# A change to a kernel

A Trainium2 kernel in raw Bass. Each change is traced through the code before it is run; then its result is given, and at the end why.

## The inputs

From the reference program:

~~~python
kernel_name = 'mk_seq_preln_d1_jaxref_r8_c86fb0'
~~~

The reference program's inputs, by name, type and shape:

~~~text
L0_attn_x: float32 [2, 1024, 512]
L0_attn_w_q: float32 [512, 512]
L0_attn_w_k: float32 [512, 128]
L0_attn_w_v: float32 [512, 128]
L0_attn_w_o: float32 [512, 512]
L0_ffn_gate_w: float32 [1376, 512]
L0_ffn_up_w: float32 [1376, 512]
L0_ffn_down_w: float32 [512, 1376]
L0_ffn_gate_a: float32 [16, 512]
L0_ffn_gate_b: float32 [1376, 16]
L0_ffn_up_a: float32 [16, 512]
L0_ffn_up_b: float32 [1376, 16]
L0_ffn_down_a: float32 [16, 1376]
L0_ffn_down_b: float32 [512, 16]
~~~

## The kernel

This version passes the check below. Parts that the changes do not touch are left out, as marked.

~~~python
from contextlib import ExitStack
import concourse.bass as bass
from concourse import mybir
ALU = mybir.AluOpType
ACT = mybir.ActivationFunctionType
F32 = mybir.dt.float32
F32R = mybir.dt.float32r
BF16 = mybir.dt.bfloat16
AX_X = mybir.AxisListType.X
P = 128
BATCH, SEQ, D = 2, 1024, 512
HEADS, KV_HEADS = 32, 8
HD = D // HEADS
KVD = HD * KV_HEADS
FH = 1376
# ... lines 16 to 18 left out
DT = D // P
CHUNK = 512
CHUNKS = BATCH * SEQ // CHUNK
CT = CHUNK // P
HT = -(-FH // P)
GU = DT * FH
WCOLS = 2 * GU + HT * D
PAIRS = BATCH * HEADS // 2
KT = SEQ // P
STEPS = PAIRS * KT
# ... lines 29 to 34 stand in the diff
STD_STEP = 30
T_STEP = 5
PARTS = 3
Q_PARTS = (0, 0, 1, 0, 1, 2)
K_PARTS = (0, 1, 0, 2, 1, 0)
QROWS = HD * len(Q_PARTS)
KROWS = QROWS + PARTS
SBANK = (4, 5, 6, 4)
PVBANK = 7
PIECE = WCOLS // PAIRS
LORA_A_COLS = 2 * D + HT * P
LORA_B_COLS = 2 * FH + D
EVENTS = PAIRS * (MAXUNITS + 1)
def events_before(i, r):
    units = 2 * (r + LEAD)
    if isinstance(i, int) and i == TURNS - 1:
        units = min(units, TURN * 2)
    return units + max(0, r // KT + 1 + (r % KT > T_STEP))
def build(nc, x, w_q, w_k, w_v, w_o, w_ffn, lora_a, lora_b, qs, ks, os_, rs, x2s, out):
    ctx = ExitStack()
    with ctx:
        def sem(name):
            return ctx.enter_context(nc.semaphore(name))
# ... lines 58 to 60 left out
        cursor = [base]
        def region(start):
            cursor[0] = start
        def at(name, shape, dt):
            size = 1
            for n in shape[1:]:
                size *= n
            nbytes = size * (2 if dt == BF16 else 4)
            t = nc.alloc_sbuf_tensor_at(name, shape, dt, offset=cursor[0])
            cursor[0] += -(-nbytes // 32) * 32
            return t
# ... lines 72 to 74 left out
        R2 = cursor[0]
        w_hi = at("w_hi", [P, WCOLS], F32R)
        R3 = cursor[0]
        region(R1)
        w_sum = at("w_sum", [P, WCOLS], F32)
        region(R1)
        w_raw = at("w_raw", [P, DT, 2 * D + 2 * KVD], F32)
        la_raw = at("la_raw", [P, LORA_A_COLS], F32)
        lb_raw = at("lb_raw", [P, LORA_B_COLS], F32)
# ... lines 84 to 91 stand in the diff
        assert cursor[0] <= R3
        region(R3)
        wo_hi = at("wo_hi", [P, DT, D], F32R)
        wo_lo = at("wo_lo", [P, DT, D], F32R)
# ... lines 96 to 102 left out
        sums = at("sums", [P, 8 * 2 * CHUNK // P], F32)
        R4 = cursor[0]
        v_all = at("v_all", [P, BATCH * KV_HEADS * KT * HD], F32)
        RQ = cursor[0]
        qaug = [at(f"qaug{i}", [P, 2, SEQ], BF16) for i in range(2)]
        kaug = [at("kaug0", [P, SEQ], BF16)]
        v_cur = [at("v_cur0", [P, KT, 32], F32)]
        stage = [at(f"stage{i}", [P, PIECE], F32) for i in range(2)]
        cursor[0] = R4 + 4 * (2 * DT * CHUNK + CT * D)
        qaug += [at(f"qaug{i}", [P, 2, SEQ], BF16) for i in range(2, 4)]
        kaug += [at("kaug1", [P, SEQ], BF16)]
        v_cur += [at("v_cur1", [P, KT, 32], F32)]
# ... lines 115 to 120 stand in the diff
        mparts = [at(f"mparts{i}", [P, P], BF16) for i in range(2)]
        mturned = [at(f"mturned{i}", [PARTS * MAXUNITS, P], BF16) for i in range(2)]
        region(RP)
# ... lines 124 to 130 stand in the diff
        region(R4)
        oh = at("oh", [P, DT, CHUNK], F32R)
        ol = at("ol", [P, DT, CHUNK], F32R)
        xz = at("xz", [P, CT, D], F32)
        z2h = at("z2h", [P, DT, CHUNK], F32R)
        z2l = at("z2l", [P, DT, CHUNK], F32R)
        act = [at(f"act{i}", [P, CHUNK], F32) for i in range(2)]
        hh = [at(f"hh{i}", [P, CHUNK], F32R) for i in range(2)]
        hl = [at(f"hl{i}", [P, CHUNK], F32R) for i in range(2)]
        x2 = [at(f"x2_{i}", [P, D], F32) for i in range(CT)]
        psum = ctx.enter_context(nc.psum_tensor("psum", [P, 8 * 512], F32))
        bank = [psum[:, 512 * i:512 * (i + 1)] for i in range(8)]
# ... lines 143 to 148 stand in the diff
        s_ones = sem("ones_set")
        s_whi = sem("proj_weights_hi")
        s_wlo = sem("proj_weights_lo")
        s_wo = sem("wo_split")
        s_la = sem("lora_split")
        s_st = sem("ln_stats")
        s_mv = sem("ln_mean_var")
        s_sd = sem("ln_std")
# ... lines 157 to 159 left out
        s_zh = sem("z_hi")
        s_zl = sem("z_lo")
        s_proj = sem("projected")
        s_q1 = sem("part1")
        s_res = sem("part1_rest")
        s_q2 = sem("part2")
        s_q3 = sem("part3")
        s_vev = sem("v_kept")
        s_qst = [sem(f"qk_stored{i}") for i in range(2)]
        s_lp = sem("lora_product")
        s_lev = [sem("lora_kept_act"), sem("lora_kept_dve")]
# ... lines 171 to 179 left out
        s_mred = sem("max_reduced")
        s_pp = sem("max_split_steps")
# ... lines 182 to 214 left out
        lora_tiles = []
        for which in range(2):
            for d in range(DT):
                for c0 in range(0, FH, 512):
                    n = min(512, FH - c0)
                    lora_tiles.append((which * D + d * P, which * FH + c0, n, which * GU + d * FH + c0))
        for h in range(HT):
            lora_tiles.append((2 * D + h * P, 2 * FH, D, 2 * GU + h * D))
# ... lines 223 to 226 left out
        def down_w(w, h, n):
            return w[0:n, 2 * GU + h * D:2 * GU + (h + 1) * D]
# ... lines 229 to 231 left out
            + [("G", 8, 0), ("G", 9, 1), ("G", 10, 0), ("T", 0, 1), ("T", 1, 0)]
        LAST_USES = [u for u in USES if u[0] == "G"]
        PER = len(USES)
# ... lines 235 to 240 stand in the diff
        def hidden_read(engine, c, h):
            if h == 0:
                if not isinstance(c, int) or c > 0:
# ... lines 244 to 247 left out
        def _(sp):
            def load_x(c, j):
                if c:
                    sp.wait_ge(s_z, CT * (c - 1) + j + 1)
                t = CT * c + j
                sp.dma_start(xin[:, j, :], x[t * P:(t + 1) * P, :]).then_inc(s_x[j], 16)
            for j in range(CT):
                load_x(0, j)
            sp.dma_start(w_raw[:, :, 0:D], w_q.rearrange("(t p) n -> p t n", p=P)).then_inc(s_w, 16)
# ... lines 257 to 278 stand in the diff
                    sp.dma_start(qaug[r % 4][HD * s:HD * (s + 1), :, :],
                                 qs[part, bass.ds(row, 2 * HD), :].rearrange("(h d) n -> d h n", d=HD))\
                      .then_inc(s_q[r % 4], 16)
            def load_k(i, r):
                row = (2 * i + r) * HD
# ... lines 284 to 289 stand in the diff
            def place_max(i, r):
                last = isinstance(i, int) and 4 * i + r == PAIRS - 1
                sp.wait_ge(s_mred, EVENTS if last else 68 * i + 17 * r + 21)
                for part in range(PARTS):
                    sp.dma_start(qaug[r % 4][QROWS + part:QROWS + part + 1, :, :],
                                 mturned[r % 2][MAXUNITS * part:MAXUNITS * (part + 1), :])\
                      .then_inc(s_mrow[r % 2], 16)
            def store_o(i, r):
                sp.wait_ge(s_ev, 4 * i + r + 1)
# ... lines 299 to 307 stand in the diff
            place_max(0, 0)
            sum_rows = os_.rearrange("(r k) n -> r k n", k=32)
            o_rows = os_.rearrange("(g h r) n -> g h r n", h=2, r=32)
# ... lines 311 to 320 left out
            def load_o(c):
# ... lines 322 to 326 left out
                for kk in range(DT):
                    g = b * HEADS + kk * 8
                    sp.dma_start(o_in[:, kk, :], o_rows[g:g + 8, h, 0:HD, :]).then_inc(s_oc[kk], 16)
                    sp.dma_start(den[:, kk, :], inv_rows[g:g + 8, h:h + 1, :].broadcast_to((8, HD, CHUNK)))\
                      .then_inc(s_oc[kk], 16)
            def load_xz(c):
                if c:
                    sp.wait_ge(s_full, use_index(c - 1, 0))
                sp.dma_start(xz[:, :, :], x[c * CHUNK:(c + 1) * CHUNK, :].rearrange("(j p) n -> p j n", p=P))\
# ... lines 336 to 339 left out
            def turn(i, last):
                first = isinstance(i, int) and i == 0
                for r in range(4):
# ... lines 343 to 347 left out
                    if not last:
                        sp.wait_ge(s_score, 4 * KT * (4 * i + r + 1))
                        load_q(i, r + 4)
                        if r % 2:
                            load_k(i, r // 2 + 2)
# ... lines 353 to 357 left out
                    if r == 3 and not first:
# ... lines 359 to 363 left out
                    if r == 0 and not first:
                        load_sums(i - 1)
                    if r == 2 and not first:
                        store_inverted(i - 1)
            turn(0, False)
            with sp.Fori(1, TURNS - 1) as i:
# ... lines 370 to 374 left out
            def load_x2(c):
                if c == 0:
                    sp.wait_ge(s_x2st, 16)
                for j in range(CT):
                    if c:
                        sp.wait_ge(s_out[j], 16 * c)
                    sp.dma_start(x2[j][:, :], x2s[c, :, j * D:(j + 1) * D]).then_inc(s_x2l[j], 16)
            for c in range(CHUNKS):
                load_x2(c)
                if c + 1 < CHUNKS:
# ... lines 385 to 391 left out
                    t = CT * c + j
                    sp.dma_start(out[t * P:(t + 1) * P, :], x2[j][:, :]).then_inc(s_out[j], 16)
            for j in range(CT):
# ... lines 395 to 402 stand in the diff
            pool.wait_ge(s_const, 3)
# ... lines 404 to 414 stand in the diff
                step = 4 * n
                parts = [mparts[par][:, MAXUNITS * k:MAXUNITS * (k + 1)] for k in range(PARTS)]
                if not isinstance(i, int) or n > 0:
                    pool.wait_ge(s_wadd, n)
                if not isinstance(i, int) or n > 1:
# ... lines 420 to 422 left out
                pool.tensor_tensor(parts[0], negmax[par][:, :], ones[:, :], ALU.mult).then_inc(s_pp, 1)
                pool.wait_ge(s_pp, step + 1)
                pool.tensor_tensor(mres[:, 0, :], negmax[par][:, :], parts[0], ALU.subtract).then_inc(s_pp, 1)
                pool.wait_ge(s_pp, step + 2)
                pool.tensor_tensor(parts[1], mres[:, 0, :], ones[:, :], ALU.mult).then_inc(s_pp, 1)
                pool.wait_ge(s_pp, step + 3)
                pool.tensor_tensor(mres[:, 1, :], mres[:, 0, :], parts[1], ALU.subtract).then_inc(s_pp, 1)
                pool.wait_ge(s_pp, step + 4)
                pool.tensor_tensor(parts[2], mres[:, 1, :], ones[:, :], ALU.mult).then_inc(s_split, 1)
            def place_v(i, r):
                if not isinstance(i, int) or i > 0 or r >= 2:
                    pool.wait_ge(s_pv, 2 * KT * (2 * i + r - 1))
                pool.tensor_copy(v_cur[r % 2][:, :, 0:HD],
                                 v_all[:, bass.ds((2 * i + r) * KT * HD, KT * HD)]
                                 .rearrange("p (k d) -> p k d", d=HD)).then_inc(s_v, 1)
            def add_lora(n, par, staged):
                cols = bass.ds(n * PIECE, PIECE)
                pool.wait_ge(s_stage[par], staged)
                pool.tensor_tensor(w_sum[:, cols], w_sum[:, cols], stage[par][:, :], ALU.add)\
                    .then_inc(s_wadd, 1)
            def high_weights(n):
                cols = bass.ds(n * PIECE, PIECE)
                pool.tensor_copy(w_hi[:, cols], w_sum[:, cols]).then_inc(s_wh, 1)
            def low_weights(n):
                cols = bass.ds(n * PIECE, PIECE)
                pool.tensor_tensor(w_lo[:, cols], w_sum[:, cols], w_hi[:, cols], ALU.subtract)\
                    .then_inc(s_wl, 1)
            def prepare_pieces(i, r):
                n = 4 * i + r
                add_lora(n, r % 2, 16 * (2 * i + r // 2 + 1))
                if not isinstance(i, int) or n >= 1:
                    high_weights(n - 1)
# ... lines 455 to 466 stand in the diff
            turn(0)
            with pool.Fori(1, TURNS) as i:
                turn(i)
# ... lines 470 to 475 left out
            def norm_o(c):
                for kk in range(DT):
# ... lines 478 to 480 left out
                    pool.tensor_tensor(ol[:, kk, :], o_in[:, kk, :], oh[:, kk, :], ALU.subtract).then_inc(s_ol, 1)
            with pool.Fori(1, CHUNKS) as c:
                norm_o(c)
        @block.scalar
        def _(a):
# ... lines 486 to 503 stand in the diff
                    if n >= 2:
                        done = 3 * c + m // 2 if m % 2 == 0 else 2 * c + m // 2
                        if done:
                            a.wait_ge(s_qst[m % 2], 16 * done)
# ... lines 508 to 513 stand in the diff
                a.activation(kept[:, b, :, CT * h:CT * (h + 1), :],
                             bank[5].rearrange("p (t k d) -> p k t d", t=CT, k=KV_HEADS), ACT.Copy)\
                    .then_inc(s_vev, 1)
# ... lines 517 to 526 stand in the diff
                if s == 0 and r >= 2:
                    a.wait_ge(s_pv, t - 1)
                a.activation(probs[(r % 2) * 4 + s][:, :], bank[SBANK[s]], ACT.Exp, scale=SCALE)\
                    .then_inc(s_exp, 1)
            def keep_o(i, r):
                a.wait_ge(s_pv, KT * (4 * i + r + 1))
                if not isinstance(i, int) or 2 * i + r // 2 > 0:
                    a.wait_ge(s_od[r % 2], 16 * (2 * i + r // 2))
                a.activation(o_raw[r % 2][:, :], bank[PVBANK], ACT.Copy).then_inc(s_ev, 1)
            def step(i, r):
                for s in range(4):
                    exp_tile(i, r, s)
                    if s == 1 and r % KT == 1 and r >= KT:
                        keep_o(i, r // KT - 1)
            for r in range(TURN + 2):
                step(0, r)
            with a.Fori(1, TURNS - 1) as i:
                for r in range(2, TURN + 2):
                    step(i, r)
            for r in range(2, TURN):
                step(TURNS - 1, r)
                if r == STD_STEP:
                    std_of(0, s_sd2, s_mv2)
            def high_o(c, kk):
                n = DT * c + kk
                a.wait_ge(s_on, n + 1)
                a.activation(oh[:, kk, :], o_in[:, kk, :], ACT.Copy).then_inc(s_oh, 1)
            def turned(c, part, k, i):
                a.wait_ge(s_full, k + 1)
                for q in range(2):
                    a.activation(z2h[:, 2 * part + q, :], slot(i, q), ACT.Copy).then_inc(s_zh2, 1)
            def gate(c, h, k, i):
                n = HT * c + h
                rows = rows_of(h)
                a.wait_ge(s_full, k + 1)
                if not (isinstance(c, int) and c == 0 and h < 2):
                    a.wait_ge(s_hl, n if h == 0 else n - 1)
                a.activation(act[h % 2][0:rows, :], slot(i, 0)[0:rows, :], ACT.Silu).then_inc(s_silu, 1)
                a.wait_ge(s_free, k + 1)
                hidden_read(a, c, h)
                a.activation(hh[h % 2][0:rows, :], act[h % 2][0:rows, :], ACT.Copy).then_inc(s_hh, 1)
# ... lines 568 to 570 left out
            def chunk(c, last):
                k = 0
                for what, n, i in (LAST_USES if last else USES):
                    at_k = use_index(c, k)
                    if what == "G":
# ... lines 576 to 578 left out
                        if not last and n == 9:
                            std_of(c + 1, s_sd2, s_mv2)
# ... lines 581 to 584 left out
            with a.Fori(1, CHUNKS - 1) as c:
                chunk(c, False)
            chunk(CHUNKS - 1, True)
        @block.vector
        def _(v):
            def stats_of(j, src, loaded, count, stat):
                v.wait_ge(loaded, count)
                v.bn_stats(stats[:, j, :], src[:, j, :]).then_inc(stat, 1)
            def rstd_of(c, stds, rstds):
# ... lines 594 to 652 stand in the diff
                    u = 2 * (r + LEAD) + q
                    pair, unit = u // MAXUNITS, u % MAXUNITS
                    if unit == 0 and (pair >= 2 or not isinstance(i, int) or i > 0):
                        v.wait_ge(s_split, 4 * i + pair - 1)
                    v.wait_ge(s_max, 68 * i + e + q + 1)
                    v.tensor_reduce(negmax[pair % 2][:, unit:unit + 1], maxslot[(e + q) % 2], AX_X, ALU.max,
                                    negate=True).then_inc(s_mred, 1)
                if turned:
                    e += units
                    pair = r // KT + 1
                    v.wait_ge(s_max, 68 * i + e + 1)
                    if not isinstance(i, int) or 2 * i + pair // 2 > 0:
                        v.wait_ge(s_mrow[pair % 2], 16 * PARTS * (2 * i + pair // 2))
# ... lines 666 to 678 stand in the diff
                    if r == INVERT_STEP:
                        invert(i - 1)
            for r in range(TURN):
                max_step(TURNS - 1, r, units_in(TURNS - 1, r), r % KT == T_STEP and r < TURN - KT)
                if r == INVERT_STEP:
                    invert(TURNS - 2)
            for kk in range(DT):
# ... lines 686 to 690 left out
                v.tensor_tensor(ol[:, kk, :], o_in[:, kk, :], oh[:, kk, :], ALU.subtract).then_inc(s_ol, 1)
# ... lines 692 to 708 left out
            def norm2(c):
                rstd_of(c, s_sd2, s_rs2)
                v.wait_ge(s_x2st, 16 * (c + 1))
                for j in range(CT):
                    v.tensor_scalar(xz[:, j, :], xz[:, j, :], mv[:, j, 0:1], rstd[:, j:j + 1],
                                    ALU.subtract, ALU.mult).then_inc(s_z2, 1)
            def low_turned(c, part, i):
                for q in range(2):
                    v.wait_ge(s_zh2, DT * c + 2 * part + q + 1)
                    v.tensor_tensor(z2l[:, 2 * part + q, :], slot(i, q), z2h[:, 2 * part + q, :],
                                    ALU.subtract).then_inc((s_zl2, s_free)[q], 1)
            def hidden(c, h, k, i, means):
                n = HT * c + h
                rows = rows_of(h)
# ... lines 723 to 725 left out
                v.tensor_tensor(act[h % 2][0:rows, :], slot(i, 1)[0:rows, :], act[h % 2][0:rows, :],
# ... lines 727 to 731 left out
                v.tensor_tensor(hl[h % 2][0:rows, :], act[h % 2][0:rows, :], hh[h % 2][0:rows, :],
                                ALU.subtract).then_inc(s_hl, 1)
            def add_out(c):
                for j in range(CT):
                    v.wait_ge(s_accr, CT * c + j + 1)
                    v.wait_ge(s_x2l[j], 16 * (c + 1))
                    v.tensor_tensor(x2[j][:, :], bank[j], x2[j][:, :], ALU.add).then_inc(s_acc, 1)
# ... lines 739 to 762 left out
            with v.Fori(1, CHUNKS - 1) as c:
                chunk(c, False)
            chunk(CHUNKS - 1, True)
        @block.tensor
        def _(pe):
            def product(dst, lhs, rhs, first, last):
                n = len(lhs)
                for t, ((lh, ll), (rh, rl)) in enumerate(zip(lhs, rhs)):
                    pe.matmul(dst, lh, rh, start=first and t == 0, stop=False)
                    pe.matmul(dst, ll, rh, start=False, stop=False)
                    ins = pe.matmul(dst, lh, rl, start=False, stop=last and t == n - 1)
                return ins
            def turn_rows(c):
                if not isinstance(c, int) or c > 0:
                    pe.wait_ge(s_zl, DT * c)
                for j in range(CT):
                    pe.wait_ge(s_z, CT * c + j + 1)
                    for d in range(DT):
                        ins = pe.transpose(bank[d][:, j * P:(j + 1) * P], z[:, j, d * P:(d + 1) * P],
# ... lines 782 to 827 stand in the diff
                pair, unit = u // MAXUNITS, u % MAXUNITS
                if unit == 0 and half == 0:
                    pe.wait_ge(s_q[pair % 4], 16 * 6 * (i + pair // 4 + 1))
                    if pair % 2 == 0:
                        pe.wait_ge(s_k[pair // 2 % 2], 16 * 6 * (i + pair // 4 + 1))
                if half == 0 and (not isinstance(i, int) or 68 * i + e >= 2):
                    pe.wait_ge(s_mred, 68 * i + e - 1)
                head, qt = unit // KT, unit % KT
                ins = pe.matmul(maxslot[e % 2][:, half * 512:(half + 1) * 512],
                                qaug[pair % 4][0:QROWS, head, qt * P:(qt + 1) * P],
                                kaug[pair // 2 % 2][0:QROWS, half * 512:(half + 1) * 512],
                                start=True, stop=True)
                if half:
                    ins.then_inc(s_max, 1)
            def turn_max(i, r, units):
                e = events_before(i, r) + units
                pair = r // KT + 1
                pe.wait_ge(s_split, 4 * i + pair + 1)
# ... lines 846 to 851 stand in the diff
                if kt == 0 and s == 0:
                    pe.wait_ge(s_mrow[pair % 2], 16 * PARTS * (2 * i + pair // 2 + 1))
                if s == 3:
                    pe.wait_ge(s_exp, 4 * t + 1)
                elif not isinstance(i, int) or t > 0:
                    pe.wait_ge(s_exp, 4 * t - (0, 2, 1)[s])
                head, half = s // 2, s % 2
                pe.matmul(bank[SBANK[s]], kaug[pair // 2 % 2][0:KROWS, kt * P:(kt + 1) * P],
                          qaug[pair % 4][0:KROWS, head, half * CHUNK:(half + 1) * CHUNK],
                          start=True, stop=True).then_inc(s_score, 1)
            def pv(i, r):
                t = TURN * i + r
                pair, kt = r // KT, r % KT
                pe.wait_ge(s_exp, 4 * t + 4)
                if kt == 0:
                    if not isinstance(i, int) or 4 * i + pair > 0:
                        pe.wait_ge(s_ev, 4 * i + pair)
                    pe.wait_ge(s_v, 2 * i + pair // 2 + 1)
                for s in range(4):
                    ins = pe.matmul(bank[PVBANK][32 * s:32 * s + 32, :], v_cur[pair // 2 % 2][:, kt, :],
                                    probs[(r % 2) * 4 + s][:, :], start=kt == 0, stop=kt == KT - 1,
                                    skip_group_check=True)
                ins.then_inc(s_pv, 1)
            def step(i, r, with_pv=True, units=2, turned=True):
                for s in range(4):
                    score(i, r, s)
                    if units:
                        max_unit(i, r, s // 2, s % 2)
                if with_pv:
# ... lines 881 to 895 stand in the diff
                for r in range(1, TURN + 1):
                    step(i, r)
            def free_wait(c, k):
                pe.wait_ge(s_free, use_index(c, 0) if k == 0 else use_index(c, k) - 1)
            def out_project(c, part, i):
                pe.wait_ge(s_ol, DT * (c + 1))
                for q in range(2):
                    rows = slice((2 * part + q) * P, (2 * part + q + 1) * P)
                    ins = product(slot(i, q), [(oh[:, d, rows], ol[:, d, rows]) for d in range(DT)],
                                  [(wo_hi[:, d, :], wo_lo[:, d, :]) for d in range(DT)], True, True)
                ins.then_inc(s_full, 1)
            def turn_rows2(c, part, i):
                pe.wait_ge(s_z2, CT * (c + 1))
                for q in range(2):
                    for j in range(CT):
                        d = 2 * part + q
                        ins = pe.transpose(slot(i, q)[:, j * P:(j + 1) * P], xz[:, j, d * P:(d + 1) * P],
                                           ident[:, :])
                ins.then_inc(s_full, 1)
            def gate_up(c, h, i):
                n = rows_of(h)
                for q, cols in enumerate((gate_w, up_w)):
                    ins = product(slot(i, q)[0:n, :], [(cols(w_hi, d, h, n), cols(w_lo, d, h, n)) for d in range(DT)],
                                  [(z2h[:, d, :], z2l[:, d, :]) for d in range(DT)], True, True)
                ins.then_inc(s_full, 1)
            def down(c, h):
                n = rows_of(h)
                pe.wait_ge(s_hl, HT * c + h + 1)
                if h == 0 and (not isinstance(c, int) or c > 0):
                    pe.wait_ge(s_acc, CT * c)
                for j in range(CT):
                    rows = slice(j * P, (j + 1) * P)
                    ins = product(bank[j], [(hh[h % 2][0:n, rows], hl[h % 2][0:n, rows])],
                                  [(down_w(w_hi, h, n), down_w(w_lo, h, n))], h == 0, h == HT - 1)
                    if h == HT - 1:
                        ins.then_inc(s_accr, 1)
                    elif j == CT - 1:
                        ins.then_inc(s_down, 1)
            for r in range(1, TURN):
                step(TURNS - 1, r, units=2 if r < TURN - LEAD else 0, turned=r < TURN - KT)
                if r == O_STEPS[0]:
                    pe.wait_ge(s_mred, EVENTS)
                    pe.wait_ge(s_wo, 2)
# ... lines 939 to 944 left out
            pv(TURNS - 1, TURN - 1)
# ... lines 946 to 964 left out
            with pe.Fori(1, CHUNKS - 1) as c:
                chunk(c, False)
            chunk(CHUNKS - 1, True)
def kernel(**inputs):
# ... lines 969 to 979 left out
    arrays = {
        "x": a["x"].reshape(BATCH * SEQ, D),
        "w_q": a["w_q"], "w_k": a["w_k"], "w_v": a["w_v"], "w_o": a["w_o"],
# ... lines 983 to 990 left out
    args += [
        nc.dram_tensor("q_parts", (PARTS, BATCH * D, SEQ), BF16).ap(),
        nc.dram_tensor("k_parts", (PARTS, BATCH * KVD, SEQ), BF16).ap(),
        nc.dram_tensor("o_sums", (PAIRS * P, CHUNK), F32).ap(),
        nc.dram_tensor("inverted_sums", (PAIRS * 4, CHUNK), F32).ap(),
        nc.dram_tensor("x_plus_attention", (CHUNKS, P, CT * D), F32).ap(),
        nc.dram_tensor("out", (BATCH * SEQ, D), F32, kind="ExternalOutput").ap(),
# ... lines 998 to 1001 left out
~~~

## The check

Each version is built for the chip and then run in the instruction-level simulator with its race detector on. The run must end, and the outputs must be finite and agree with the reference within bounds. A version can fail by a data race, a semaphore race, a deadlock, NaN or inf, wrong values, a read of memory that it has not written, or a refusal by the build. The simulator fills memory that was never written with NaN and refuses most reads of bytes that still belong to an earlier tile. The race detector takes semaphore waits and drains, with what follows from them, as order. Queue order serves between TensorE's matmuls and transposes, except in the row-tile case below; on another engine it does not order a compute instruction's write after an earlier compute instruction's read, whatever the distance. It also counts as data races, when nothing orders them, two engines on one PSUM bank and 32-partition quadrant, reads included; two matmuls from different row tiles of one tiling mode into one bank and quadrant; and two Pool instructions in which different Q7 cores both read or both write the same 16 partitions, the cores being counted from each operand's start partition. A wait on an engine's compute instruction covers its earlier compute instructions. Most reads of SBUF or PSUM bytes last written under another tensor's name are refused, padding included.

## Change 1, to the kernel above

~~~diff
--- before.py
+++ after.py
@@ -29,6 +29,7 @@
 TURN = 4 * KT
 TURNS = STEPS // TURN
 MAXUNITS = 2 * KT
+TURN_BEHIND = 2
 LEAD = 12
 INVERT_STEP = 20
 O_STEPS = (24, 26)
@@ -84,8 +85,8 @@
         region(R2)
         xin = at("xin", [P, CT, D], F32)
         z = at("z", [P, CT, D], F32)
-        zh = at("zh", [P, DT, CHUNK], F32R)
-        zl = at("zl", [P, DT, CHUNK], F32R)
+        zh = [at("zh0", [P, DT, CHUNK], F32R)]
+        zl = [at("zl0", [P, DT, CHUNK], F32R)]
         qp = [at(f"qp{i}", [P, PARTS, CHUNK], BF16) for i in range(2)]
         wp_hi = at("wp_hi", [P, DT, D + 2 * KVD], F32R)
         wp_lo = at("wp_lo", [P, DT, D + 2 * KVD], F32R)
@@ -115,6 +116,7 @@
         RP = cursor[0]
         probs = [at(f"probs{i}", [P, CHUNK], F32) for i in range(8)]
         o_raw = [at(f"o_raw{i}", [P, CHUNK], F32) for i in range(2)]
+        cursor[0] = max(cursor[0], RP + 4 * (LORA_A_COLS + LORA_B_COLS))
         negmax = [at(f"negmax{i}", [P, MAXUNITS], F32) for i in range(2)]
         mres = at("mres", [P, 2, MAXUNITS], F32)
         ones = at("ones", [P, MAXUNITS], F32)
@@ -124,7 +126,11 @@
         la = at("la", [P, LORA_A_COLS], F32R)
         lb = at("lb", [P, LORA_B_COLS], F32R)
         region(RQ)
+        zh += [at("zh1", [P, DT, CHUNK], F32R)]
+        cursor[0] += 2 * SEQ + 4 * KT * 32
+        zl += [at("zl1", [P, DT, CHUNK], F32R)]
         res = [at(f"res{i}", [P, CHUNK], F32) for i in range(2)]
+        assert cursor[0] <= RQ + 4 * (DT * CHUNK + CT * D) + 4 * SEQ * 2
         region(R4)
         den = at("den", [P, DT, CHUNK], F32)
         o_in = at("o_in", [P, DT, CHUNK], F32)
@@ -143,6 +149,7 @@
         maxslot = [psum[:, 0:1024], psum[:, 1024:2048]]
         s_x = [sem(f"x_loaded{j}") for j in range(CT)]
         s_w = sem("proj_weights_loaded")
+        s_wor = sem("wo_loaded")
         s_lora = sem("lora_loaded")
         s_zero = sem("lora_zeroed")
         s_const = sem("constants_set")
@@ -235,6 +242,20 @@
         AHEAD = 4
         def use_index(c, k):
             return AHEAD + PER * c + k
+        def lora_bank(n):
+            return 4 + n % 4
+        def lora_kept(n):
+            k = 3 * (n // 4) + n % 4 + 1
+            return (s_lev[1], n // 4 + 1) if n % 4 == 3 else (s_lev[0], k)
+        LORA_TILES = len(lora_tiles)
+        LORA_KEPT = [sum(n % 4 != 3 for n in range(LORA_TILES)), LORA_TILES // 4]
+        BESIDE_PROJECT = range(-LEAD, -LEAD + 4)
+        BESIDE_V = range(-LEAD + 4, -LEAD + 8)
+        BESIDE_LORA = range(-LEAD + 8, 0)
+        GROUP = -(-LORA_TILES // len(BESIDE_LORA))
+        def lora_group(r):
+            first = GROUP * (r - BESIDE_LORA[0])
+            return range(first, min(LORA_TILES, first + GROUP))
         def slot(i, part):
             return bank[4 + 2 * i + part]
         block = ctx.enter_context(nc.Block())
@@ -257,22 +278,14 @@
             sp.dma_start(w_raw[:, :, D:D + KVD], w_k.rearrange("(t p) n -> p t n", p=P)).then_inc(s_w, 16)
             sp.dma_start(w_raw[:, :, D + KVD:D + 2 * KVD],
                          w_v.rearrange("(t p) n -> p t n", p=P)).then_inc(s_w, 16)
+            for j in range(CT):
+                load_x(1, j)
             sp.dma_start(w_raw[:, :, D + 2 * KVD:2 * D + 2 * KVD],
-                         w_o.rearrange("(t p) n -> p t n", p=P)).then_inc(s_w, 16)
+                         w_o.rearrange("(t p) n -> p t n", p=P)).then_inc(s_wor, 16)
             sp.wait_ge(s_zero, 2)
             for quad in range(4):
                 sp.dma_start(la_raw[32 * quad:32 * quad + RANK, :], lora_a).then_inc(s_lora, 16)
                 sp.dma_start(lb_raw[32 * quad:32 * quad + RANK, :], lora_b).then_inc(s_lora, 16)
-            for c in range(CHUNKS):
-                if c + 1 < CHUNKS:
-                    for j in range(CT):
-                        load_x(c + 1, j)
-                b, h = c // 2, c % 2
-                for m in range(5):
-                    sp.wait_ge(s_q3, 5 * c + m + 1)
-                    dst = (qs[:, b * D + m * P:b * D + (m + 1) * P, h * CHUNK:(h + 1) * CHUNK] if m < 4
-                           else ks[:, b * KVD:(b + 1) * KVD, h * CHUNK:(h + 1) * CHUNK])
-                    sp.dma_start(dst.rearrange("t p n -> p t n"), qp[m % 2][:, :, :]).then_inc(s_qst[m % 2], 16)
             def load_q(i, r):
                 row = (4 * i + r) * 2 * HD
                 for s, part in enumerate(Q_PARTS):
@@ -284,6 +297,25 @@
                 for s, part in enumerate(K_PARTS):
                     sp.dma_start(kaug[r % 2][HD * s:HD * (s + 1), :], ks[part, bass.ds(row, HD), :])\
                       .then_inc(s_k[r % 2], 16)
+            for j in range(CT):
+                load_x(2, j)
+            for c in range(CHUNKS):
+                b, h = c // 2, c % 2
+                if c == CHUNKS - 1:
+                    sp.wait_ge(s_qst[0], 16 * 3 * c)
+                    sp.wait_ge(s_qst[1], 16 * 2 * c)
+                    sp.wait_ge(s_proj, 6 * c)
+                    load_k(0, 0)
+                    for r in range(2):
+                        load_q(0, r)
+                for m in range(5):
+                    sp.wait_ge(s_q3, 5 * c + m + 1)
+                    dst = (qs[:, b * D + m * P:b * D + (m + 1) * P, h * CHUNK:(h + 1) * CHUNK] if m < 4
+                           else ks[:, b * KVD:(b + 1) * KVD, h * CHUNK:(h + 1) * CHUNK])
+                    sp.dma_start(dst.rearrange("t p n -> p t n"), qp[m % 2][:, :, :]).then_inc(s_qst[m % 2], 16)
+                    if m == 3 and c + 3 < CHUNKS:
+                        for j in range(CT):
+                            load_x(c + 3, j)
             def load_piece(i, r):
                 sp.dma_start(stage[r % 2][:, :], w_ffn[:, bass.ds((4 * i + r) * PIECE, PIECE)])\
                   .then_inc(s_stage[r % 2], 16)
@@ -299,9 +331,8 @@
                 sp.dma_start(os_[bass.ds((4 * i + r) * P, P), :], o_raw[r % 2][:, :]).then_inc(s_od[r % 2], 16)
             sp.wait_ge(s_qst[0], 16 * 3 * CHUNKS)
             sp.wait_ge(s_qst[1], 16 * 2 * CHUNKS)
-            for r in range(2):
-                load_k(0, r)
-            for r in range(4):
+            load_k(0, 1)
+            for r in range(2, 4):
                 load_q(0, r)
             for r in range(2):
                 load_piece(0, r)
@@ -395,8 +426,6 @@
                 sp.wait_ge(s_out[j], 16 * CHUNKS)
         @block.gpsimd
         def _(pool):
-            pool.memset(la_raw[:, :], 0.0).then_inc(s_zero, 1)
-            pool.memset(lb_raw[:, :], 0.0).then_inc(s_zero, 1)
             pool.memset(ident[:, :], 0.0).then_inc(s_const, 1)
             pool.memset(ident_b[:, :], 0.0).then_inc(s_const, 1)
             pool.memset(eps[:, :], EPS).then_inc(s_const, 1)
@@ -404,11 +433,21 @@
             for t in (ident, ident_b):
                 pool.affine_select(out=t[:, :], in_=t[:, :], compare_op=ALU.not_equal, fill=1.0, base=0,
                                    pattern=[[-1, P]], channel_multiplier=1).then_inc(s_const, 1)
-            pool.wait_ge(s_w, 64)
+            pool.memset(la_raw[:, :], 0.0).then_inc(s_zero, 1)
+            pool.memset(lb_raw[:, :], 0.0).then_inc(s_zero, 1)
+            pool.wait_ge(s_wor, 16)
             wo_raw = w_raw[:, :, D + 2 * KVD:2 * D + 2 * KVD]
             pool.tensor_scalar(wo_hi[:, :, :], wo_raw, 1.0, None, ALU.mult).then_inc(s_wo, 1)
             pool.wait_ge(s_wo, 1)
             pool.tensor_tensor(wo_lo[:, :, :], wo_raw, wo_hi[:, :, :], ALU.subtract).then_inc(s_wo, 1)
+            pool.wait_ge(s_lora, 16 * 8)
+            pool.tensor_copy(la[:, :], la_raw[:, :]).then_inc(s_la, 1)
+            pool.tensor_copy(lb[:, :], lb_raw[:, :]).then_inc(s_la, 1)
+            for n, (t, raw, q0, q1) in enumerate(((la, la_raw, 2, 4), (lb, lb_raw, 1, 2), (lb, lb_raw, 3, 4))):
+                rows = slice(32 * q0, 32 * q1)
+                pool.wait_ge(s_la, n + 2)
+                pool.tensor_tensor(t[rows, :], raw[rows, :], t[rows, :], ALU.subtract).then_inc(s_la, 1)
+            pool.wait_ge(s_la, 5)
             def split_max(i, r):
                 par = r % 2
                 n = 4 * i + r
@@ -455,12 +494,13 @@
                 if not isinstance(i, int) or n >= 2:
                     low_weights(n - 2)
             pool.wait_ge(s_ones, 7)
-            pool.wait_ge(s_vev, CHUNKS)
-            pool.wait_ge(s_lev[0], (len(lora_tiles) + 1) // 2)
-            pool.wait_ge(s_lev[1], len(lora_tiles) // 2)
             def turn(i):
                 for r in range(4):
                     split_max(i, r)
+                    if isinstance(i, int) and i == 0 and r == 0:
+                        pool.wait_ge(s_vev, CHUNKS)
+                        pool.wait_ge(s_lev[0], LORA_KEPT[0])
+                        pool.wait_ge(s_lev[1], LORA_KEPT[1])
                     if r % 2 == 0:
                         place_v(i, r // 2)
                     prepare_pieces(i, r)
@@ -486,18 +526,17 @@
             def std_of(c, stds, count):
                 a.wait_ge(count, CT * (c + 1))
                 a.activation(std[:, :], mv[:, :, 1], ACT.Sqrt, bias=eps[:, 0:1]).then_inc(stds, 1)
-            a.wait_ge(s_w, 64)
-            a.activation(wp_hi[:, :, :], w_raw[:, :, 0:D + 2 * KVD], ACT.Copy).then_inc(s_whi, 1)
             a.wait_ge(s_const, 3)
             std_of(0, s_sd, s_mv)
-            for c in range(CHUNKS):
+            a.wait_ge(s_w, 48)
+            a.activation(wp_hi[:, :, :], w_raw[:, :, 0:D + 2 * KVD], ACT.Copy).then_inc(s_whi, 1)
+            def high_rows(c):
                 for d in range(DT):
                     a.wait_ge(s_tr, DT * c + d + 1)
-                    if c and d == 0:
-                        a.wait_ge(s_proj, 6 * c)
-                    a.activation(zh[:, d, :], bank[d], ACT.Copy).then_inc(s_zh, 1)
-                if c + 1 < CHUNKS:
-                    std_of(c + 1, s_sd, s_mv)
+                    a.activation(zh[(c + 1) % 2][:, d, :], bank[d], ACT.Copy).then_inc(s_zh, 1)
+            high_rows(0)
+            std_of(1, s_sd, s_mv)
+            for c in range(CHUNKS):
                 for m in range(5):
                     n = 5 * c + m
                     a.wait_ge(s_proj, 6 * c + m + 1)
@@ -508,6 +547,10 @@
                     a.activation(qp[m % 2][:, 0, :], bank[(4, 5, 6, 7, 4)[m]], ACT.Copy).then_inc(s_q1, 1)
                     a.wait_ge(s_res, n + 1)
                     a.activation(qp[m % 2][:, 1, :], res[n % 2][:, :], ACT.Copy).then_inc(s_q2, 1)
+                    if m == TURN_BEHIND and c + 1 < CHUNKS:
+                        high_rows(c + 1)
+                        if c + 2 < CHUNKS:
+                            std_of(c + 2, s_sd, s_mv)
                 a.wait_ge(s_proj, 6 * c + 6)
                 b, h = c // 2, c % 2
                 kept = v_all[:, :].rearrange("p (b k t d) -> p b k t d", b=BATCH, k=KV_HEADS, t=KT)
@@ -517,10 +560,12 @@
             a.wait_ge(s_wo, 2)
             a.wait_ge(s_wlo, 1)
             a.wait_ge(s_la, 5)
-            for n in range(0, len(lora_tiles), 2):
-                _, _, cols, at0 = lora_tiles[n]
-                a.wait_ge(s_lp, n + 1)
-                a.activation(w_sum[:, at0:at0 + cols], bank[n % 8][:, 0:cols], ACT.Copy).then_inc(s_lev[0], 1)
+            for n in range(LORA_TILES):
+                if n % 4 != 3:
+                    _, _, cols, at0 = lora_tiles[n]
+                    a.wait_ge(s_lp, n + 1)
+                    a.activation(w_sum[:, at0:at0 + cols], bank[lora_bank(n)][:, 0:cols], ACT.Copy)\
+                        .then_inc(s_lev[0], 1)
             def exp_tile(i, r, s):
                 t = TURN * i + r
                 a.wait_ge(s_score, 4 * t + s + 1)
@@ -594,59 +639,24 @@
                 v.wait_ge(stds, c + 1)
                 v.reciprocal(rstd[:, :], std[:, :]).then_inc(rstds, 1)
                 v.wait_ge(rstds, c + 1)
-            def norm(c):
+            def mean_var(c):
                 for j in range(CT):
                     stats_of(j, xin, s_x[j], 16 * (c + 1), s_st)
                 v.wait_ge(s_st, CT * (c + 1))
                 for j in range(CT):
                     v.bn_aggr(mv[:, j, :], stats[:, j, :]).then_inc(s_mv, 1)
+            def norm(c):
                 rstd_of(c, s_sd, s_rs)
                 if c:
                     v.wait_ge(s_tr, DT * c)
                 for j in range(CT):
                     v.tensor_scalar(z[:, j, :], xin[:, j, :], mv[:, j, 0:1], rstd[:, j:j + 1],
                                     ALU.subtract, ALU.mult).then_inc(s_z, 1)
-            for i in range(2):
-                v.memset(kaug[i][QROWS:KROWS, :], 1.0).then_inc(s_ones, 1)
-                v.memset(v_cur[i][:, :, :], 1.0).then_inc(s_ones, 1)
-            norm(0)
-            v.wait_ge(s_whi, 1)
-            v.tensor_tensor(wp_lo[:, :, :], w_raw[:, :, 0:D + 2 * KVD], wp_hi[:, :, :], ALU.subtract)\
-                .then_inc(s_wlo, 1)
-            for c in range(CHUNKS):
+            def low_rows(c):
                 for d in range(DT):
                     v.wait_ge(s_zh, DT * c + d + 1)
-                    v.tensor_tensor(zl[:, d, :], bank[d], zh[:, d, :], ALU.subtract).then_inc(s_zl, 1)
-                if c == 0:
-                    v.wait_ge(s_lora, 16 * 8)
-                    v.tensor_copy(la[:, :], la_raw[:, :]).then_inc(s_la, 1)
-                    v.tensor_copy(lb[:, :], lb_raw[:, :]).then_inc(s_la, 1)
-                    v.wait_ge(s_la, 2)
-                    for t, raw, q0, q1 in ((la, la_raw, 2, 4), (lb, lb_raw, 1, 2), (lb, lb_raw, 3, 4)):
-                        rows = slice(32 * q0, 32 * q1)
-                        v.tensor_tensor(t[rows, :], raw[rows, :], t[rows, :], ALU.subtract).then_inc(s_la, 1)
-                if c + 1 < CHUNKS:
-                    norm(c + 1)
-                for m in range(5):
-                    n = 5 * c + m
-                    v.wait_ge(s_q1, n + 1)
-                    if n >= 2:
-                        v.wait_ge(s_q2, n - 1)
-                        v.wait_ge(s_q3, n - 1)
-                    v.tensor_tensor(res[n % 2][:, :], bank[(4, 5, 6, 7, 4)[m]], qp[m % 2][:, 0, :], ALU.subtract)\
-                        .then_inc(s_res, 1)
-                    v.wait_ge(s_q2, n + 1)
-                    v.tensor_tensor(qp[m % 2][:, 2, :], res[n % 2][:, :], qp[m % 2][:, 1, :], ALU.subtract)\
-                        .then_inc(s_q3, 1)
-            v.wait_ge(s_wo, 2)
-            for n in range(1, len(lora_tiles), 2):
-                _, _, cols, at0 = lora_tiles[n]
-                v.wait_ge(s_lp, n + 1)
-                v.tensor_copy(w_sum[:, at0:at0 + cols], bank[n % 8][:, 0:cols]).then_inc(s_lev[1], 1)
-            v.wait_ge(s_lp, len(lora_tiles))
-            for i in range(2):
-                v.memset(mparts[i][:, :], 0.0).then_inc(s_ones, 1)
-            v.memset(ones[:, :], 1.0).then_inc(s_ones, 1)
+                    v.tensor_tensor(zl[(c + 1) % 2][:, d, :], bank[d], zh[(c + 1) % 2][:, d, :], ALU.subtract)\
+                        .then_inc(s_zl, 1)
             def max_step(i, r, units, turned):
                 e = events_before(i, r)
                 for q in range(units):
@@ -666,13 +676,58 @@
                     v.tensor_copy(mturned[pair % 2][:, :],
                                   maxslot[e % 2][0:PARTS * MAXUNITS, 0:P // 2].bitcast(BF16))\
                         .then_inc(s_mred, 1)
+            mean_var(0)
+            for i in range(2):
+                v.memset(kaug[i][QROWS:KROWS, :], 1.0).then_inc(s_ones, 1)
+                v.memset(v_cur[i][:, :, :], 1.0).then_inc(s_ones, 1)
+                v.memset(mparts[i][:, :], 0.0).then_inc(s_ones, 1)
+            v.memset(ones[:, :], 1.0).then_inc(s_ones, 1)
+            norm(0)
+            v.wait_ge(s_whi, 1)
+            v.tensor_tensor(wp_lo[:, :, :], w_raw[:, :, 0:D + 2 * KVD], wp_hi[:, :, :], ALU.subtract)\
+                .then_inc(s_wlo, 1)
+            low_rows(0)
+            mean_var(1)
+            norm(1)
+            for c in range(CHUNKS):
+                for m in range(5):
+                    n = 5 * c + m
+                    v.wait_ge(s_q1, n + 1)
+                    if n >= 2:
+                        v.wait_ge(s_q2, n - 1)
+                        v.wait_ge(s_q3, n - 1)
+                    v.tensor_tensor(res[n % 2][:, :], bank[(4, 5, 6, 7, 4)[m]], qp[m % 2][:, 0, :], ALU.subtract)\
+                        .then_inc(s_res, 1)
+                    v.wait_ge(s_q2, n + 1)
+                    v.tensor_tensor(qp[m % 2][:, 2, :], res[n % 2][:, :], qp[m % 2][:, 1, :], ALU.subtract)\
+                        .then_inc(s_q3, 1)
+                    if m == 1 and c + 2 < CHUNKS:
+                        mean_var(c + 2)
+                    if m == TURN_BEHIND and c + 1 < CHUNKS:
+                        low_rows(c + 1)
+                        if c + 2 < CHUNKS:
+                            norm(c + 2)
+                    if m and c == CHUNKS - 1:
+                        max_step(0, BESIDE_PROJECT[m - 1], 2, False)
+            for r in BESIDE_V:
+                max_step(0, r, 2, False)
+            v.wait_ge(s_wo, 2)
+            v.wait_ge(s_la, 5)
+            for r in BESIDE_LORA:
+                max_step(0, r, 2, r % KT == T_STEP)
+                for n in lora_group(r):
+                    if n % 4 == 3:
+                        _, _, cols, at0 = lora_tiles[n]
+                        v.wait_ge(s_lp, n + 1)
+                        v.tensor_copy(w_sum[:, at0:at0 + cols], bank[lora_bank(n)][:, 0:cols])\
+                            .then_inc(s_lev[1], 1)
             def units_in(i, r):
                 return 2 if i < TURNS - 1 or r < TURN - LEAD else 0
             def invert(i):
                 v.wait_ge(s_sum, 16 * (i + 1))
                 v.reciprocal(sums[:, :], sums[:, :]).then_inc(s_inv, 1)
-            for r in range(-LEAD, TURN):
-                max_step(0, r, 2, r % KT == T_STEP and r > -KT)
+            for r in range(TURN):
+                max_step(0, r, 2, r % KT == T_STEP)
             with v.Fori(1, TURNS - 1) as i:
                 for r in range(TURN):
                     max_step(i, r, 2, r % KT == T_STEP)
@@ -782,46 +837,6 @@
                                            ident[:, :])
                         if j == CT - 1:
                             ins.then_inc(s_tr, 1)
-            def project(c):
-                first = isinstance(c, int) and c == 0
-                pe.wait_ge(s_zl, DT * (c + 1))
-                for m in range(5):
-                    if m == 0 and not first:
-                        pe.wait_ge(s_res, 5 * c)
-                    if m == 1 and not first:
-                        pe.wait_ge(s_vev, c)
-                    if m in (2, 3) and not first:
-                        pe.wait_ge(s_res, 5 * c - 4 + m)
-                    if m == 4:
-                        pe.wait_ge(s_res, 5 * c + 1)
-                    w = slice(m * P, (m + 1) * P)
-                    product(bank[(4, 5, 6, 7, 4)[m]],
-                            [(wp_hi[:, d, w], wp_lo[:, d, w]) for d in range(DT)],
-                            [(zh[:, d, :], zl[:, d, :]) for d in range(DT)], True, True).then_inc(s_proj, 1)
-                pe.wait_ge(s_res, 5 * c + 2)
-                w = slice(D + KVD, D + 2 * KVD)
-                for j in range(CT):
-                    rows = slice(j * P, (j + 1) * P)
-                    ins = product(bank[5][:, rows],
-                                  [(zh[:, d, rows], zl[:, d, rows]) for d in range(DT)],
-                                  [(wp_hi[:, d, w], wp_lo[:, d, w]) for d in range(DT)], True, True)
-                ins.then_inc(s_proj, 1)
-            pe.wait_ge(s_const, 5)
-            turn_rows(0)
-            pe.wait_ge(s_wlo, 1)
-            project(0)
-            with pe.Fori(1, CHUNKS) as c:
-                turn_rows(c)
-                project(c)
-            pe.wait_ge(s_la, 5)
-            pe.wait_ge(s_zl, DT * CHUNKS)
-            pe.wait_ge(s_res, 5 * CHUNKS)
-            pe.wait_ge(s_vev, CHUNKS)
-            for n, (acol, bcol, cols, _) in enumerate(lora_tiles):
-                if n >= 8:
-                    pe.wait_ge(s_lev[n % 2], (n - 8) // 2 + 1)
-                pe.matmul(bank[n % 8][:, 0:cols], la[:, acol:acol + P], lb[:, bcol:bcol + cols],
-                          start=True, stop=True).then_inc(s_lp, 1)
             def max_unit(i, r, q, half):
                 e = events_before(i, r) + q
                 u = 2 * (r + LEAD) + q
@@ -846,6 +861,61 @@
                 pe.wait_ge(s_mred, 68 * i + e - 1)
                 pe.transpose(maxslot[e % 2][:, 0:P // 2].bitcast(BF16),
                              mparts[pair % 2][:, :], ident_b[:, :]).then_inc(s_max, 1)
+            def max_units(r):
+                for q in range(2):
+                    for half in range(2):
+                        max_unit(0, r, q, half)
+            def project(c):
+                hi, lo = zh[(c + 1) % 2], zl[(c + 1) % 2]
+                pe.wait_ge(s_zl, DT * (c + 1))
+                for m in range(5):
+                    if m == 0 and c:
+                        pe.wait_ge(s_res, 5 * c)
+                    if m == 1 and c:
+                        pe.wait_ge(s_vev, c)
+                    if m in (2, 3) and c:
+                        pe.wait_ge(s_res, 5 * c - 4 + m)
+                    if m == 4:
+                        pe.wait_ge(s_res, 5 * c + 1)
+                    w = slice(m * P, (m + 1) * P)
+                    product(bank[(4, 5, 6, 7, 4)[m]],
+                            [(wp_hi[:, d, w], wp_lo[:, d, w]) for d in range(DT)],
+                            [(hi[:, d, :], lo[:, d, :]) for d in range(DT)], True, True).then_inc(s_proj, 1)
+                    if m == TURN_BEHIND and c + 1 < CHUNKS:
+                        turn_rows(c + 1)
+                    if m and c == CHUNKS - 1:
+                        max_units(BESIDE_PROJECT[m - 1])
+                pe.wait_ge(s_res, 5 * c + 2)
+                w = slice(D + KVD, D + 2 * KVD)
+                for j in range(CT):
+                    rows = slice(j * P, (j + 1) * P)
+                    ins = product(bank[5][:, rows],
+                                  [(hi[:, d, rows], lo[:, d, rows]) for d in range(DT)],
+                                  [(wp_hi[:, d, w], wp_lo[:, d, w]) for d in range(DT)], True, True)
+                    if j == CT - 1:
+                        ins.then_inc(s_proj, 1)
+                    if c == CHUNKS - 1:
+                        max_units(BESIDE_V[j])
+            pe.wait_ge(s_const, 5)
+            turn_rows(0)
+            pe.wait_ge(s_wlo, 1)
+            for c in range(CHUNKS):
+                project(c)
+            pe.wait_ge(s_la, 5)
+            pe.wait_ge(s_ones, 7)
+            for r in BESIDE_LORA:
+                max_units(r)
+                if r % KT == T_STEP:
+                    turn_max(0, r, 2)
+                if r == BESIDE_LORA[0]:
+                    pe.wait_ge(s_res, 5 * CHUNKS)
+                    pe.wait_ge(s_vev, CHUNKS)
+                for n in lora_group(r):
+                    acol, bcol, cols, _ = lora_tiles[n]
+                    if n >= 4:
+                        pe.wait_ge(*lora_kept(n - 4))
+                    pe.matmul(bank[lora_bank(n)][:, 0:cols], la[:, acol:acol + P], lb[:, bcol:bcol + cols],
+                              start=True, stop=True).then_inc(s_lp, 1)
             def score(i, r, s):
                 t = TURN * i + r
                 pair, kt = r // KT, r % KT
@@ -881,15 +951,8 @@
                     pv(i, r - 1)
                 if r % KT == T_STEP and turned:
                     turn_max(i, r, units)
-            pe.wait_ge(s_lev[0], (len(lora_tiles) + 1) // 2)
-            pe.wait_ge(s_lev[1], len(lora_tiles) // 2)
-            pe.wait_ge(s_ones, 4)
-            for r in range(-LEAD, 0):
-                for q in range(2):
-                    for half in range(2):
-                        max_unit(0, r, q, half)
-                if r % KT == T_STEP and r > -KT:
-                    turn_max(0, r, 2)
+            for i in range(2):
+                pe.wait_ge(s_lev[i], LORA_KEPT[i])
             for r in range(TURN + 1):
                 step(0, r, with_pv=r > 0)
             with pe.Fori(1, TURNS - 1) as i:
~~~

### Trace

1. Hunks in order.
- `TURN_BEHIND = 2`.
- `zh`, `zl` become lists; index 0 stays in R2.
- `negmax`, `mres`, `ones`, `mparts`, `mturned` move past the end of `la`/`lb`.
- `zh1`, `zl1`, then `res`, in region RQ, with an assert.
- New `s_wor`.
- LoRA banks 4..7, `lora_kept`, `LORA_KEPT`, the `BESIDE_*` ranges.
- SP: earlier x loads, `w_o` on `s_wor`, early `load_k(0,0)` and `load_q(0,0..1)`.
- Pool: memsets reordered, LoRA split moved here from DVE, waits moved behind `split_max(0,0)`.
- ACT: `high_rows`, `std_of` reordered, three of four LoRA evictions.
- DVE: `mean_var` split from `norm`, memsets moved to the start, `max_step` interleaved.
- PE: `project` unrolled with `turn_rows(c+1)` and `max_units` inside; LoRA interleaved.

2. Layout of RQ, in bytes per partition. `v_all` is 2·8·8·16·4 = 8192, so RQ = R4+8192.
- Attention names: `qaug0` 0..4096, `qaug1` ..8192, `kaug0` ..10240, `v_cur0` ..11264. PIECE = 16640/32 = 520, so the stages cover 11264..15424.
- `qaug2` starts at R4+24576 = RQ+16384, `qaug3` 20480, `kaug1` 24576.
- New names: `zh1` 0..8192; the skip of 2048+1024 steps over `kaug0` and `v_cur0`; `zl1` 11264..19456; `res` 19456..23552.
- The assert bound is 4·4096+8192 = 24576, which holds.
- So `zh1` aliases `qaug0/1`; `zl1` aliases the stages and `qaug2`; `res` aliases `qaug2/3`. The early memsets on `kaug` and `v_cur` touch none of them.

3. Do the early q loads overwrite `zh1` in use? Chunk c uses index (c+1)%2: chunks 0 and 2 use `zh1`, chunk 3 uses `zh0`. At c=3 `sp.wait_ge(s_proj, 6 * c)` = 18 covers all of project(2). DVE's reads in `low_rows(2)` precede it through `pe.wait_ge(s_zl, DT * (c + 1))`. The DRAM source is batch 0, stored by chunks 0 and 1; the `s_qst` waits 144 and 96 cover chunks 0..2. `load_q(0,2..3)` and `load_piece` follow the waits for all 20 stores, and each store follows `s_q3`, hence the last `res` use.

4. `zh`/`zl` reuse after the removed `a.wait_ge(s_proj, 6 * c)`. `high_rows(c+1)` overwrites the buffer of project(c-1). ACT has waited `s_proj >= 6c+3` at m=2, past 6c. `low_rows(c+1)` follows through `s_zh`. Banks 0..3: `turn_rows(c+1)` waits `s_zl >= 4(c+1)`, which follows ACT's reads through `s_zh`. At c=3 `project` waits `s_zl >= 16` before any `max_units` writes `maxslot` (banks 0..3).

5. LayerNorm state.
- `load_x(c,j)` waits `s_z >= 4(c-1)+j+1`, after `bn_stats` and `norm` of the previous chunk; one DMA per `s_x[j]` is in flight.
- `mean_var(1)` rewrites `stats` and `mv`. DVE has waited `s_sd >= 1`, which follows `s_mv >= 4`. `low_rows(0)` waited `s_zh`, which follows `s_tr` and `s_z >= 4`.
- `mean_var(c+2)` at m=1 rewrites `mv`, read by `norm(c+1)`, an earlier DVE instruction. At m=1 `v.wait_ge(s_q3, n - 1)` with n=5c+1 asks 5c. For c=1 that is the m=4 instruction of chunk 0, issued after `norm(2)`... the reader of interest for `mean_var(3)` is `norm(2)` at c=0, m=2, so it is covered.
- For c=0, n=1 has no such wait. `stats_of` waits `s_x[j] >= 48`, and `load_x(2,j)` waited `s_z >= 5+j`; j=3 gives 8, all of `norm(1)`, before `bn_aggr`.
- `std_of(c+2)` waits `s_mv`, which covers the earlier `reciprocal`. The `rstd` rewrite follows `s_sd`, then `s_mv`, then the `norm` before it.
- `norm(c+2)` waits `s_tr >= 4(c+2)` before rewriting `z`.

6. Deadlock on SP. `load_x(1,j)` needs `norm(0)`, which needs only x0 and `std_of(0)`. `load_x(2)` needs `norm(1)`, needing `s_whi` and `s_w` = 48, issued earlier. `load_x(3)` after store m=3 needs `norm(2)`, done at m=2. `mean_var(3)` consumes it at c=1. No cycle here.

7. Max events. `events_before(0,r)` for r=-12..-5: r//8+1+(r%8>5) gives -1, 0, 0, 0, 0.., so e = 2(r+12). r%8==5 inside `BESIDE_LORA` (-4..-1) holds at r=-3, as before; r=-11 is passed `False`. PE order per r: units, turn, LoRA; DVE matches. `max_step` at c=3,m follows `s_q3` on DVE, and PE's `s_mred` waits refer to earlier events only. `turn_max` needs `s_split >= 1`: `split_max(0,0)` now precedes the `s_lev` waits on Pool, so PE is not blocked by its own later LoRA. Two wait lines of `split_max` are left out.

8. LoRA counts. Tiles = 2·4·3+11 = 35, GROUP 9. Tiles with n%4==3: 3..31, eight; `LORA_KEPT` = [27, 8]. `lora_kept(0)` = (`s_lev[0]`,1), (3) = (`s_lev[1]`,1), (4) = (`s_lev[0]`,4): correct. Banks 4..7 are free after `s_res >= 20`, `s_vev >= 4`. `w_sum` overlays R1: ACT waits `s_wo`, `s_wlo`, `s_la`; DVE waits `s_wo`, `s_la`, and its own `wp_lo` read is covered by later self-waits.

9. The LoRA split on Pool. Both copies increment `s_la` to 2. Then `pool.wait_ge(s_la, n + 2)` gives 2, 3, 4: each subtract waits for the one before it. The slices are la[64:128], lb[32:64], lb[96:128]. All three operands start at the same partition and sit in SBUF; the passing code's `wo_lo` and `low_weights` show F32R outputs from Pool being built.
- Core counting from the start partition: the copy of `la` has core 4 on partitions 64..79; the subtract has core 0 there. The wait at 2 orders them.
- lb[32:64] and lb[96:128] are ordered by the wait at 4; `pool.wait_ge(s_la, 5)` closes the group against `split_max`.

10. The two copies against the moved memsets. `la_raw` memset, DMA after `s_zero >= 2`, copy after `s_lora >= 128`: ordered. The copies use full partitions on different tensors. `affine_select` increments `s_const` to 5 as before; `s_zero` memsets touch other bytes.

11. Early `ones`, `mparts` memsets. `la`+`lb` = 4·(2432+3264) = 22784; `probs`+`o_raw` = 20480, so the cursor moves to RP+22784 and the small tiles clear `lb`. The small tiles move by 2304 bytes; the total cannot be formed, since the R1..R3 lines are left out. `s_ones` still reaches 2·3+1 = 7, and both waiters ask 7. `negmax` writes beside `lb` reads are disjoint. `probs` writes follow `s_score`, after PE's `LORA_KEPT` waits.

12. Semaphores with several incrementers. `s_w` waits 48, the full count of three DMAs; `s_wor` 16. `s_q[0]`, `s_k[0]` are waited at 96, the full count. `s_qst` waits at 144/96 on SP come before chunk 3's stores are issued. `place_v` at i=0 follows `s_vev >= 4`, the `v_all` writers.

13. Weighing. No fault follows from the printed lines. The riskiest new access is the DMA into `qaug0/1` over `zh1` while project(3) runs; `sp.wait_ge(s_proj, 6 * c)` at c=3 closes it. Residual risks are the unformed SBUF total and Pool's partition-offset subtracts. The forecast is a pass.

Verdict before the run: it passes the check (chance of passing: 66 in 100).

### Result

The version passed the check.

## Why change 1 passed

A near version failed with a data race:

~~~text
RaceCondition: Serialization hazard (Pool instruction with Q7 core 0 reading SBUF partitions 96-111 then Pool instruction with Q7 core 6 reading SBUF partitions 96-111): the earlier instruction is Pool instruction #19 and engine Pool is only synchronized with Pool instructions through #18 when the current instruction issues; two Q7 cores both reading, or both writing, the same 16 SBUF partitions at the same time can corrupt data and hang the Pool engine (seen on trn2 hardware). Make the Pool engine wait for the earlier instruction's completion before it issues the current one.
Earlier instruction:
[cut]
~~~

From that version to this one:

~~~diff
--- before.py
+++ after.py
@@ -448,4 +448,5 @@
                 pool.wait_ge(s_la, n + 2)
                 pool.tensor_tensor(t[rows, :], raw[rows, :], t[rows, :], ALU.subtract).then_inc(s_la, 1)
+            pool.wait_ge(s_la, 5)
             def split_max(i, r):
                 par = r % 2
~~~

The weakest place is the LoRA split, which the change moves from DVE to Pool. Its last subtract works on `lb[96:128]`, so, counted from the start partition, core 0 reads partitions 96-111. `pool.wait_ge(s_la, n + 2)` at n=2 asks 4, which covers only up to the subtract before it. That matches the message: synchronized through #18, racing with #19.

The later instruction, core 6 on 96-111, starts at partition 0. It is likely the first `tensor_tensor` of `split_max(0, 0)`, reading `negmax` and `ones`; the message is cut. Pair 0's 16 maxima come from r = -12..-5, before DVE and PE wait `s_la >= 5`, so those waits give no order. `pool.wait_ge(s_la, 5)` counts 2 copies plus 3 subtracts and closes it. The original kernel ran these subtracts on DVE, where no Q7 rule applies.

The deciding rule comes from the check and the message: two Q7 cores both reading the same 16 partitions need a wait, even on different tensors. The Trainium skill, "GPSIMD Engine Reference", agrees that consecutive Pool instructions are no barrier between cores. On the chip: not run.

The trace in hindsight. Step 9 decided it: it counted cores from the start partition and named `pool.wait_ge(s_la, 5)` against `split_max`. Step 13 ranked the DMA over `zh1` as riskiest and left the Pool subtracts as a residual risk.

Step 7 is false twice. "gives -1, 0, 0, 0, 0.." should start -1, -1, 0, since r=-11 has r%8 = 5, not above 5; `max(0, ...)` makes it harmless. "Two wait lines of `split_max` are left out": three lines are left out, and their content is a guess.

Step 11 rested on left-out region lines, but names too many: `R2 = cursor[0]` and `R3 = cursor[0]` are printed, while the start of R1 and lines 96 to 102 are not. The pass settles the SBUF fit and that the build accepts the partition-offset Pool subtracts; chip behaviour is not run.

To carry over. When partition-sliced operations move onto Pool, count the Q7 cores from each operand's start partition. Check that the last sliced instruction, not only those before it, is waited on before the next Pool instruction that reaches the same partitions from another start.
